# A change to a kernel

A Trainium2 kernel in raw Bass. Each change is traced through the code before it is run; then its result is given, and at the end why.

## The inputs

From the reference program:

~~~python
kernel_name = 'mk_xattn_ffn_d1_seqx_r8_7d802f'
~~~

The reference program's inputs, by name, type and shape:

~~~text
x: float32 [8, 56, 128]
ctx_768: float32 [8, 1500, 96]
L0_xattn_Wq: float32 [128, 512]
L0_xattn_Wk: float32 [96, 512]
L0_xattn_Wv: float32 [96, 512]
L0_xattn_Wout: float32 [512, 128]
L0_xattn_bout: float32 [128]
L0_ffn_clip_x: float32 [1]
L0_ffn_clip_down: float32 [1]
L0_ffn_w_gate: float32 [352, 128]
L0_ffn_w_up: float32 [352, 128]
L0_ffn_w_down: float32 [128, 352]
~~~

## The kernel

This version passes the check below. Parts that the changes do not touch are left out, as marked.

~~~python
import concourse.bass as bass
from concourse import mybir
from contextlib import ExitStack
F32 = mybir.dt.float32
F32R = mybir.dt.float32r
BF16 = mybir.dt.bfloat16
I8 = mybir.dt.int8
ACT = mybir.ActivationFunctionType
ALU = mybir.AluOpType
AX = mybir.AxisListType
B, S, D = 8, 56, 128
M, C = 1500, 96
H, DH = 8, 64
F = 352
KT = 125
T = M // KT
HQ = H * S
G = 4
GQ = HQ // G
MC = 500
NM = M // MC
CHUNKS = G * NM
PAIRS = B // 2
TOK = 2 * S
ALLTOK = B * S
LAG = 3
LO_POOL = tuple(range(0, T, 2))
LO_DVE = tuple(range(1, T, 2))
HALF_T = T // 2
THIRD_T = T // 3
FIRST_CHUNK_PLAN = (0, 0, 1, 1, 1, 1, 2, 2, 2, 2)
FULL_HEADS = 3
HP = H // 2
RING = 4
SCALE = DH ** -0.5
EPS = 1e-5
QMAX = 127.0
QUARTERS = [slice(0, ALLTOK // 4), slice(ALLTOK // 4, ALLTOK // 2)]
HALVES = [slice(0, ALLTOK // 2), slice(ALLTOK // 2, ALLTOK)]
FT = [(0, 128), (128, 128), (256, 96)]
def chunks_at(b, t):
    if t >= T - 2:
        return [(b + 2, t - (T - 2))] if b + 2 < B else []
    if b + 1 >= B:
        return []
    if b == 0:
        return [(1, c) for c in range(sum(FIRST_CHUNK_PLAN[:t]), sum(FIRST_CHUNK_PLAN[:t + 1]))]
    return [(b + 1, t + 2)]
def lo_before(n, tiles):
    return len(tiles) * (n // T) + sum(t < n % T for t in tiles)
def program(nc, x_d, ctxT_d, ctx_d, wqkT_d, wvT_d, wout_d, misc_d, wg_d, wu_d, wd_d, out_d):
    stack = ExitStack()
    with stack:
        def sb(name, shape, dt=F32):
            return stack.enter_context(nc.sbuf_tensor(name, shape, dt))
        def ps(name, cols=512, dt=F32):
            return stack.enter_context(nc.psum_tensor(name, [128, cols], dt))
        def sem(name):
            return stack.enter_context(nc.semaphore(name))
        ident = sb("ident", [128, 128])
# ... lines 61 to 63 left out
        wqk = sb("wqk", [D, 2, HP, C])
# ... lines 65 to 68 left out
        x_in = sb("x_in", [TOK, PAIRS, D])
        xb = sb("xb", [TOK, PAIRS, D])
        stats = sb("stats", [TOK, PAIRS, 6])
        mv = sb("mv", [TOK, PAIRS, 2])
        rstd = sb("rstd", [TOK, PAIRS])
# ... lines 74 to 76 left out
        xn = sb("xn", [TOK, PAIRS, D])
        xnT = sb("xnT", [D, ALLTOK])
# ... lines 79 to 86 left out
        q_hi = sb("q_hi", [C + 1, B, HQ], F32R)
        q_lo = sb("q_lo", [C, B, HQ], F32R)
        ctxT_in = [sb(f"ctxT_in{p}", [C, M]) for p in range(2)]
        ctxT_hi = [sb(f"ctxT_hi{p}", [C + 1, M], F32R) for p in range(3)]
        ctxT_lo = [sb(f"ctxT_lo{p}", [C, M], F32R) for p in range(2)]
        ctx_in = [sb(f"ctx_in{p}", [KT, T, C]) for p in range(2)]
# ... lines 93 to 95 left out
        maxima = [sb(f"maxima{p}", [GQ, G]) for p in range(2)]
        e_full = sb("e_full", [KT, RING, HQ])
# ... lines 98 to 119 left out
        silu = sb("silu", [128, 3, ALLTOK])
        up2 = sb("up2", [96, ALLTOK])
        h_flat = sb("h_flat", [128, 3 * ALLTOK + 1])
        hh = h_flat[:, 0:3 * ALLTOK].rearrange("p (f i) -> p f i", i=ALLTOK)
# ... lines 124 to 127 left out
        x1T, y = sb("x1T", [D, ALLTOK]), sb("y", [D, ALLTOK])
        warm = sb("warm", [1, 2])
        filler = sb("filler", [128, 1], BF16)
        q_full = [buf[0:C, j, S:ALLTOK] for buf in (silu, hh) for j in range(3)]
        p_sw = ps("p_sw", 2 * 512)
        p_m = ps("p_m", NM * 512)
        p_n = ps("p_n", NM * 512)
        p_s = [p_sw[:, 512 * i:512 * i + 512] for i in range(2)]
        p_mb = [p_m[:, 512 * i:512 * i + 512] for i in range(NM)]
        p_nb = [p_n[:, 512 * i:512 * i + 512] for i in range(NM)]
        p_o, p_x = p_nb[0:2], p_nb[2]
        q_banks = [p_s[0], p_s[1], p_s[0], p_s[1], p_mb[0], p_mb[1], p_mb[2], p_o[1]]
        qk_banks = [p_s, p_nb[0:2], p_s, p_s]
        first_q = [p_x[0:C, 0:GQ], p_x[0:C, GQ:2 * GQ], p_s[1][0:C, 0:GQ], p_s[1][0:C, GQ:2 * GQ]]
        g_banks = [p_s[0], p_s[1], p_x]
        g0_banks = [p_x, p_s[0], p_o[1]]
        u2_banks = [p_mb[2], p_o[0]]
# ... lines 145 to 163 left out
        ctx_loaded = [sem(f"ctx_loaded{p}") for p in range(2)]
        norm_half = [sem(f"norm_half{k}") for k in range(2)]
        max_moved = [sem(f"max_moved{p}") for p in range(2)]
        block = stack.enter_context(nc.Block())
        def key_piece(k):
            return slice(k * MC, (k + 1) * MC)
        def wait_ctxT_hi(eng, b, k):
            if b == 0 and k == 0:
                eng.wait_ge(s.ctxT0_hi_made, 1)
            elif b == 0:
                eng.wait_ge(s.ctxT0_rest_made, k)
            elif b == 1:
                eng.wait_ge(s.ctxT1_hi_made, k + 1)
            else:
                eng.wait_ge(s.ctxT_hi_made, NM * (b - 2) + k + 1)
        def wait_ctxT_lo(eng, b):
            if b == 0:
                eng.wait_ge(s.first_ctxT_lo_made, NM)
            else:
                eng.wait_ge(s.ctxT_lo_made, NM * b)
        def wait_ctxT_in(eng, b):
            if b % 2:
                eng.wait_ge(ctxT_loaded[1], 16 * (b // 2 + 1))
            else:
                eng.wait_ge(ctxT_loaded[0], 16 * (b // 2))
        @block.sync
        def _(sp):
            def load_ctxT(b):
                sp.dma_start(ctxT_in[b % 2][:, :], ctxT_d[b, :, :]).then_inc(ctxT_loaded[b % 2], 16)
            def load_ctx(b):
                sp.dma_start(ctx_in[b % 2][:, :, :].rearrange("k t c -> k (t c)"), ctx_d[b, :, :])\
                    .then_inc(ctx_loaded[b % 2], 16)
            def move_max(b, g):
                sp.wait_ge(s.max_made, G * (b - 1) + g + 1)
                sp.dma_start(q_hi[C:C + 1, b, g * GQ:(g + 1) * GQ].bitcast(F32),
                             maxima[b % 2][:, g:g + 1]).then_inc(max_moved[b % 2], 16)
            sp.dma_start(x_in[:, 0, :], x_d[:, 0, :]).then_inc(s.x0_loaded, 16)
            sp.dma_start(wqkT[:, 0, :], wqkT_d[:, 0, :]).then_inc(qk_loaded[0], 16)
            for k in range(NM):
                sp.dma_start(ctxT_in[0][:, key_piece(k)], ctxT_d[0, :, key_piece(k)]).then_inc(first_ctxT_loaded[k], 16)
            sp.dma_start(wqkT[:, 2:HP, :], wqkT_d[:, 2:HP, :]).then_inc(qk_loaded[2], 16)
            sp.wait_ge(first_ctxT_loaded[1], 16)
            load_ctxT(1)
            load_ctx(0)
            sp.wait_ge(s.minus_made, 1)
            for p in range(1, 3):
                sp.dma_start(ctxT_hi[p][C:C + 1, :].bitcast(F32), ctxT_hi[0][C:C + 1, :].bitcast(F32)).then_inc(s.minus_copied, 16)
            for g in range(G - 2):
                sp.wait_ge(s.first_max_made, g + 1)
                sp.dma_start(q_hi[C:C + 1, 0, g * GQ:(g + 1) * GQ].bitcast(F32), maxima[0][:, g:g + 1])\
                    .then_inc(max_moved[0], 16)
            wait_ctxT_lo(sp, 0)
            load_ctx(1)
            load_ctxT(2)
            sp.dma_start(wvT[:, :, :], wvT_d).then_inc(s.vo_loaded, 16)
            sp.dma_start(wout[:, :, :], wout_d).then_inc(s.vo_loaded, 16)
            sp.dma_start(misc[:, :], misc_d).then_inc(s.misc_loaded, 16)
            sp.dma_start(wg[:, 0:2, :], wg_d[0:256, :].rearrange("(t p) h -> p t h", p=128)).then_inc(s.ffn_loaded, 16)
            sp.dma_start(wg[0:96, 2, :], wg_d[256:F, :]).then_inc(s.ffn_loaded, 16)
            sp.dma_start(wu[:, 0:2, :], wu_d[0:256, :].rearrange("(t p) h -> p t h", p=128)).then_inc(s.ffn_loaded, 16)
            sp.dma_start(wu[0:96, 2, :], wu_d[256:F, :]).then_inc(s.ffn_loaded, 16)
            sp.dma_start(wd[:, :], wd_d).then_inc(s.ffn_loaded, 16)
# ... lines 226 to 238 left out
        def _(pool):
# ... lines 240 to 246 left out
            for p in range(2):
                pool.memset(ctx_hi[p][:, :, C:D].bitcast(F32), 1.0).then_inc(s.ones_made, 1)
                pool.wait_ge(s.ones_made, p + 1)
            pool.wait_ge(s.ln0_step, 3)
            pool.tensor_tensor(rstd[:, 0:1], veps[:, 0:1], minus_half[:, 0:1], ALU.pow).then_inc(s.pow_made, 1)
            pool.wait_ge(s.pow_made, 1)
            pool.wait_ge(s.ln_step, 3)
            pool.tensor_tensor(rstd[:, 1:PAIRS], veps[:, 1:PAIRS], minus_half[:, 1:PAIRS], ALU.pow)\
                .then_inc(s.pow_made, 1)
            pool.wait_ge(s.pow_made, 2)
            pool.wait_ge(s.shift_made, 1)
            pool.wait_ge(s.ctxT0_hi_made, 1)
            pool.wait_ge(s.ctxT0_rest_made, 2)
            for k in range(NM):
                pool.tensor_tensor(ctxT_lo[0][:, key_piece(k)], ctxT_in[0][:, key_piece(k)], ctxT_hi[0][0:C, key_piece(k)],
                                   ALU.subtract).then_inc(s.first_ctxT_lo_made, 1)
            pool.wait_ge(s.first_q_full_made, 3)
            pool.tensor_tensor(q_lo[:, 0, :], e_full[0:C, 0, :], q_hi[0:C, 0, :], ALU.subtract)\
                .then_inc(s.first_q_lo_made, 1)
            pool.wait_ge(s.first_q_lo_made, 1)
            pool.wait_ge(ctx_loaded[0], 16)
            pool.tensor_copy(ctx_hi[0][:, :, 0:C], ctx_in[0][:, :, :]).then_inc(s.first_ctx_hi_made, 1)
            pool.wait_ge(s.first_ctx_hi_made, 1)
            def split_q_lo(h):
                pool.wait_ge(s.q_full_made, h + 1)
                pool.tensor_tensor(q_lo[:, 1:B, h * S:(h + 1) * S],
                                   q_full[h].rearrange("p (b i) -> p b i", i=S),
                                   q_hi[0:C, 1:B, h * S:(h + 1) * S], ALU.subtract).then_inc(s.q_lo_made, 1)
                pool.wait_ge(s.q_lo_made, h + 1)
            def split_ctxT_lo(b, k):
                wait_ctxT_hi(pool, b, k)
                if k == 0 and b >= 2:
                    pool.wait_ge(s.scored, T * (b - 1))
                pool.tensor_tensor(ctxT_lo[b % 2][:, key_piece(k)], ctxT_in[b % 2][:, key_piece(k)],
                                   ctxT_hi[b % 3][0:C, key_piece(k)], ALU.subtract).then_inc(s.ctxT_lo_made, 1)
                pool.wait_ge(s.ctxT_lo_made, NM * (b - 1) + k + 1)
            def split_ctx_lo(b, k):
                if b:
                    pool.wait_ge(s.ctx_hi_made, 2 * (b - 1) + (1 if k == 0 else 2))
                if k == 0 and b >= 2:
                    pool.wait_ge(s.pv_done, T * (b - 1))
                tiles = slice(k * THIRD_T, (k + 1) * THIRD_T)
                pool.tensor_tensor(ctx_lo[b % 2][:, tiles, :], ctx_in[b % 2][:, tiles, :], ctx_hi[b % 2][:, tiles, 0:C],
                                   ALU.subtract).then_inc(s.ctx_lo_made, 1)
                pool.wait_ge(s.ctx_lo_made, 3 * b + k + 1)
            for k in range(3):
                split_ctx_lo(0, k)
            for n in range(T * B):
                b, t = divmod(n, T)
# ... lines 296 to 298 left out
                    pool.tensor_tensor(e_lo[:, k, :], e_full[:, k, :], e_hi[:, k, :], ALU.subtract)\
                        .then_inc(s.lo_made, 1)
                    pool.wait_ge(s.lo_made, lo_before(n + 1, LO_POOL))
                if b == 0 and t in (0, 2, 4):
                    split_q_lo(t // 2)
                if b == 0 and t in (5, 7, 9):
                    split_ctxT_lo(1, (t - 5) // 2)
                if b == 0 and t == T - 1:
# ... lines 307 to 355 left out
        def _(act):
            act.wait_ge(s.warm_made, 1)
            act.activation(warm[:, :], warm[:, :], ACT.Exp)
            act.dma_start(x_in[:, 1:PAIRS, :], x_d[:, 1:PAIRS, :]).then_inc(s.x_loaded, 16)
            act.dma_start(wqkT[:, 1, :], wqkT_d[:, 1, :]).then_inc(qk_loaded[1], 16)
            def copy_wqk(j, banks):
                act.wait_ge(s.wqk_made, j + 1)
                act.activation(wqk[:, :, j, :], banks[:, 0:1024].rearrange("d (k c) -> d k c", k=2)[:, :, 0:C], ACT.Copy)\
                    .then_inc(s.wqk_copied, 1)
            def split_first_q(g):
                act.wait_ge(s.first_q_made, g + 1)
                act.activation(q_hi[0:C, 0, g * GQ:(g + 1) * GQ], first_q[g], ACT.Copy).then_inc(s.first_q_hi_made, 1)
                act.activation(e_full[0:C, 0, g * GQ:(g + 1) * GQ], first_q[g], ACT.Copy).then_inc(s.first_q_full_made, 1)
            copy_wqk(0, p_sw)
            act.wait_ge(s.xnT_made, 1)
            act.activation(xnT[:, 0:TOK], p_mb[2][:, 0:TOK], ACT.Copy, scale=-0.5).then_inc(s.xnT_copied, 1)
            split_first_q(0)
            copy_wqk(1, p_n)
            act.wait_ge(s.shift_made, 1)
            for p in (1, 2):
                act.activation(xn[:, p, :], x_in[:, p, :], ACT.Identity, bias=nt[:, p:p + 1], scale=rstd[:, p:p + 1])\
                    .then_inc(s.xn_made, 1)
            split_first_q(1)
            act.wait_ge(s.wqk_made, 3)
            act.activation(wqk[:, :, 2:HP, :].rearrange("d k j c -> d k (j c)"),
                           p_sw[:, 0:1024].rearrange("d (k c) -> d k c", k=2)[:, :, 0:2 * C], ACT.Copy).then_inc(s.wqk_copied, 1)
            act.wait_ge(s.first_q_made, G)
            act.activation(q_hi[0:C, 0, 2 * GQ:HQ], p_s[1][0:C, 0:2 * GQ], ACT.Copy).then_inc(s.first_q_hi_made, 2)
            act.wait_ge(s.xnT_made, 2)
            act.activation(xnT[:, TOK:ALLTOK], p_s[0][:, 0:ALLTOK - TOK], ACT.Copy, scale=-0.5).then_inc(s.xnT_copied, 1)
            act.activation(e_full[0:C, 0, 2 * GQ:HQ], p_s[1][0:C, 0:2 * GQ], ACT.Copy).then_inc(s.first_q_full_made, 1)
            def row_copy():
                act.wait_ge(s.row_made, 1)
                act.activation(q_hi[C:C + 1, 0, 2 * GQ:HQ], p_mb[2][C:C + 1, 2 * GQ:HQ], ACT.Copy).then_inc(max_moved[0], 32)
            def split_q(h):
                q_psum = q_banks[h][0:C, S:ALLTOK]
                act.wait_ge(s.q_made, h + 1)
                act.activation(q_hi[0:C, 1:B, h * S:(h + 1) * S], q_psum.rearrange("p (b i) -> p b i", i=S), ACT.Copy)\
                    .then_inc(s.q_hi_made, 1)
                if h < FULL_HEADS:
                    act.activation(q_full[h], q_psum, ACT.Copy).then_inc(s.q_full_made, 1)
            def ctxT1_hi(k):
                if k == 0:
                    wait_ctxT_in(act, 1)
                act.activation(ctxT_hi[1][0:C, key_piece(k)], ctxT_in[1][:, key_piece(k)], ACT.Copy)\
                    .then_inc(s.ctxT1_hi_made, 1)
            for h in range(2):
                split_q(h)
                ctxT1_hi(h)
            split_q(2)
            split_q(3)
            row_copy()
            split_q(4)
            def split_ctxT_hi(b, k):
                if k == 0:
                    wait_ctxT_in(act, b)
                    if b >= 3:
                        act.wait_ge(s.scored, T * (b - 2))
                act.activation(ctxT_hi[b % 3][0:C, key_piece(k)], ctxT_in[b % 2][:, key_piece(k)], ACT.Copy)\
                    .then_inc(s.ctxT_hi_made, 1)
            def split_ctx_hi(b, k):
                if k == 0:
                    act.wait_ge(ctx_loaded[b % 2], 16 * (b // 2 + 1))
                    if b >= 2:
                        act.wait_ge(s.pv_done, T * (b - 1))
                tiles = slice(k * HALF_T, (k + 1) * HALF_T)
                act.activation(ctx_hi[b % 2][:, tiles, 0:C], ctx_in[b % 2][:, tiles, :], ACT.Copy)\
                    .then_inc(s.ctx_hi_made, 1)
            for n in range(T * B):
                b, t = divmod(n, T)
                k = n % RING
                if b == 0 and t in (1, 2, 3):
                    split_q(4 + t)
                if b == 1 and t == 2:
                    act.wait_ge(s.misc_loaded, 16)
                    act.activation(sig127[:, :], misc[:, D:D + 2], ACT.Exp, scale=-1.0).then_inc(s.clip_exp, 1)
                act.wait_ge(s.scored, n + 1)
                if n >= RING:
                    act.wait_ge(s.pv_done, n - RING + 1)
# ... lines 435 to 439 left out
                else:
# ... lines 441 to 445 left out
                    if n == LO_DVE[0]:
                        act.wait_ge(s.first_max_made, G)
                    else:
                        act.wait_ge(s.lo_dve_made, lo_before(n, LO_DVE))
                    if n == T + 9:
                        act.wait_ge(s.wvo_copied, 2)
                    act.activation(p_x[0:KT, 0:HQ], p_s[n % 2][0:KT, 0:HQ], ACT.Exp, scale=SCALE)\
                        .then_inc(s.exp_made, 1)
                if n == 0:
                    ctxT1_hi(2)
                if t in (3, 6) and b + 1 < B:
                    split_ctx_hi(b + 1, t // 3 - 1)
                if t in (4, 7, 10) and b + 2 < B:
# ... lines 459 to 500 left out
            act.wait_ge(s.h8_made, 1)
            act.activation(hq[:, 1, :], h8[:, 1, :], ACT.Copy).then_inc(s.h1_quantised, 1)
            act.wait_ge(s.y_step, 3)
            act.dma_start(out_d[:, HALVES[1]], y[:, HALVES[1]]).then_inc(s.out_stored, 16)
        @block.vector
        def _(dve):
            dve.memset(filler[:, :], 0.0).then_inc(s.filler_made, 1)
            dve.memset(warm[:, :], 0.0).then_inc(s.warm_made, 1)
            dve.memset(ctxT_hi[0][C:C + 1, :].bitcast(F32), -1.0).then_inc(s.minus_made, 1)
            dve.memset(hh[96:128, 2, :], 0.0)
            dve.memset(wmax[:, :], 1.0).then_inc(s.w_step, 1)
            dve.wait_ge(s.x0_loaded, 16)
            dve.bn_stats(stats[:, 0, :], x_in[:, 0, :]).then_inc(s.ln0_step, 1)
            dve.wait_ge(s.ln0_step, 1)
            dve.bn_aggr(mv[:, 0, :], stats[:, 0, :]).then_inc(s.ln0_step, 1)
            dve.wait_ge(s.ln0_step, 2)
            dve.tensor_scalar(veps[:, 0:1], mv[:, 0, 1:2], EPS, None, ALU.add).then_inc(s.ln0_step, 1)
            dve.wait_ge(s.x_loaded, 16)
            for p in range(1, PAIRS):
# ... lines 520 to 537 left out
            dve.wait_ge(first_ctxT_loaded[0], 16)
            dve.tensor_copy(ctxT_hi[0][0:C, key_piece(0)], ctxT_in[0][:, key_piece(0)]).then_inc(s.ctxT0_hi_made, 1)
            for k in range(1, NM):
                dve.wait_ge(first_ctxT_loaded[k], 16)
                dve.tensor_copy(ctxT_hi[0][0:C, key_piece(k)], ctxT_in[0][:, key_piece(k)]).then_inc(s.ctxT0_rest_made, 1)
            dve.wait_ge(s.ln_step, 3)
            dve.wait_ge(s.pow_made, 2)
            newton(dve, rstd[:, 1:PAIRS], nt[:, 1:PAIRS], veps[:, 1:PAIRS], s.ln_step, 3)
            dve.scalar_tensor_tensor(nt[:, 1:PAIRS], mv[:, 1:PAIRS, 0], -1.0, rstd[:, 1:PAIRS], ALU.mult, ALU.mult)\
                .then_inc(s.shift_made, 1)
            dve.tensor_scalar(xn[:, 3, :], x_in[:, 3, :], mv[:, 3, 0:1], rstd[:, 3:4], ALU.subtract, ALU.mult).then_inc(s.xn3_made, 1)
            def first_max(g):
                dve.wait_ge(s.max_scored, NM * (g + 1))
                banks = (p_m, p_n)[g % 2][0:GQ, :].rearrange("p (k c) -> p k c", k=NM)
                dve.reduce_max(maxima[0][:, g:g + 1], banks[:, :, 0:MC], AX.XY).then_inc(s.first_max_made, 1)
            def split_q_lo(h):
                dve.wait_ge(s.q_hi_made, h + 1)
                heads_q = slice(h * S, (h + 1) * S)
                dve.tensor_tensor(q_lo[:, 1:B, heads_q],
                                  q_banks[h][0:C, S:ALLTOK].rearrange("p (b i) -> p b i", i=S),
                                  q_hi[0:C, 1:B, heads_q], ALU.subtract).then_inc(s.last_q_lo_made, 1)
            def chunk(b, c):
                dve.wait_ge(s.max_scored, CHUNKS * b + c + 1)
                dve.reduce_max(chunk_max[:, c // NM, c % NM:c % NM + 1], p_mb[c % NM][0:GQ, 0:MC], AX.X)\
                    .then_inc(s.chunk_max_made, 1)
            def group(b, g):
                dve.wait_ge(s.chunk_max_made, CHUNKS * (b - 1) + NM * g + NM)
                dve.reduce_max(maxima[b % 2][:, g:g + 1], chunk_max[:, g, :], AX.X).then_inc(s.max_made, 1)
            for g in range(G):
                first_max(g)
            def e_lo_from_psum(n):
                k = n % RING
                dve.wait_ge(s.exp_made, 2 * n + 2)
                dve.tensor_tensor(e_lo[:, k, :], p_x[0:KT, 0:HQ], e_hi[:, k, :], ALU.subtract).then_inc(s.lo_dve_made, 1)
# ... lines 572 to 596 left out
                def columns(k, cols, blocks, heads):
                    dve.transpose(den_t[:, cols], p_o[1][C:128, cols]).then_inc(step[k], 1)
                def invert():
                    for k in range(2):
                        dve.wait_ge(step[k], 1)
                    dve.reciprocal(inv_t[0:32, :], den_t[:, :].rearrange("p (k j) -> p k j", j=32)[:, :, 0]).then_inc(s.inverted, 1)
# ... lines 603 to 643 left out
            def layernorm2(p):
                dve.tensor_scalar(x1_now[:, :], x1_now[:, :], mv2[:, 0:1], None, ALU.subtract)\
                    .then_inc(s.x_centred, 1)
                dve.wait_ge(s.pow2_made, 4 * p + 4)
                dve.wait_ge(s.x_centred, p + 1)
                dve.tensor_scalar(xh[:, p, :], x1_now[:, :], rstd2[:, :], -0.5, ALU.mult, ALU.mult).then_inc(s.xh_made, 1)
# ... lines 650 to 672 left out
                        dve.tensor_copy(q, w8[0:w.shape[0], cols]).then_inc(s.w_quantised, 1)
            for b in range(B):
                if b == 0:
                    split_q_lo(3)
                    split_q_lo(4)
                for t in range(T):
                    n = T * b + t
                    at = chunks_at(b, t)
                    for nb, c in at:
                        chunk(nb, c)
                        if c % NM == NM - 1:
                            group(nb, c // NM)
                    if b == 0 and t in (1, 2, 3):
                        split_q_lo(4 + t)
                    if n and (n - 1) % T in LO_DVE:
                        e_lo_from_psum(n - 1)
                    if b == 1 and t == 8:
# ... lines 690 to 800 left out
        def _(pe):
            def busy(n, bank, cols=512):
                for _ in range(n):
                    pe.matmul(bank[:, 0:cols], filler[:, :].to_broadcast([128, 128]),
                              filler[:, :].to_broadcast([128, cols]), start=True, stop=True)
# ... lines 806 to 823 left out
            def first_max_chunks(g):
                pe.wait_ge(s.first_q_hi_made, g + 1)
                if g >= 2:
                    pe.wait_ge(s.first_max_made, g - 1)
                for k in range(NM):
                    if g == 1 and k == 2:
                        pe.wait_ge(s.first_q_full_made, 2)
                    if g == 0:
                        wait_ctxT_hi(pe, 0, k)
                    pe.matmul((p_mb, p_nb)[g % 2][k][0:GQ, 0:MC], q_hi[0:C, 0, g * GQ:(g + 1) * GQ],
                              ctxT_hi[0][0:C, key_piece(k)], start=True, stop=True).then_inc(s.max_scored, 1)
            def max_chunk(b, c):
                g, k = c // NM, c % NM
                if g == 0:
                    wait_ctxT_hi(pe, b, k)
                if b == 1 and k == 0:
                    pe.wait_ge(s.q_hi_made, 2 * g + 2)
                if b == 1 and c < 3:
                    pe.wait_ge(s.last_q_lo_made, c + 2)
                done = CHUNKS * (b - 1) + c - NM + 1
                if done > 0:
                    pe.wait_ge(s.chunk_max_made, done)
                pe.matmul(p_mb[k][0:GQ, 0:MC], q_hi[0:C, b, g * GQ:(g + 1) * GQ],
                          ctxT_hi[b % 3][0:C, key_piece(k)], start=True, stop=True).then_inc(s.max_scored, 1)
            def scores(n):
                b, t = divmod(n, T)
                if t == 0:
                    wait_ctxT_lo(pe, b)
                    if b == 0:
                        pe.wait_ge(s.first_q_lo_made, 1)
                        pe.wait_ge(s.q_full_made, FULL_HEADS)
                if n == 1:
                    pe.wait_ge(s.last_q_lo_made, 1)
                if n >= 2:
                    pe.wait_ge(s.exp_made, 2 * (n - 1))
                keys = slice(t * KT, (t + 1) * KT)
                o = p_s[n % 2][0:KT, 0:HQ]
                pe.matmul(o, ctxT_lo[b % 2][:, keys], q_hi[0:C, b, :], start=True, stop=False)
                pe.matmul(o, ctxT_hi[b % 3][0:C, keys], q_lo[:, b, :], start=False, stop=False)
                if t == 0:
                    pe.wait_ge(max_moved[b % 2], 16 * G * (b // 2 + 1))
                pe.matmul(o, ctxT_hi[b % 3][:, keys], q_hi[:, b, :], start=False, stop=True).then_inc(s.scored, 1)
            def weighted(n):
                b, t = divmod(n, T)
                k, o = n % RING, p_o[b % 2]
                if t == 0:
                    if b == 1:
                        pe.wait_ge(s.last_q_lo_made, H - FULL_HEADS)
                    elif b >= 2:
                        pe.wait_ge(s.attn_made, b - 1)
                    if b in (3, 5):
                        pe.wait_ge(s.x1_made, (b - 1) // 2)
                    if b == 2:
                        pe.wait_ge(s.wvo_copied, 2)
                if t % THIRD_T == 0:
                    pe.wait_ge(s.ctx_lo_made, 3 * b + t // THIRD_T + 1)
                pe.wait_ge(s.exp_made, 2 * n + 1)
                pe.matmul(o[:, 0:HQ], ctx_hi[b % 2][:, t, :], e_hi[:, k, :], start=(t == 0), stop=False,
                          skip_group_check=True)
                pe.matmul(o[0:C, 0:HQ], ctx_lo[b % 2][:, t, :], e_hi[:, k, :], start=False, stop=False,
                          skip_group_check=True)
                if t in LO_POOL:
                    pe.wait_ge(s.lo_made, lo_before(n, LO_POOL) + 1)
                else:
                    pe.wait_ge(s.lo_dve_made, lo_before(n, LO_DVE) + 1)
                pe.matmul(o[:, 0:HQ], ctx_hi[b % 2][:, t, :], e_lo[:, k, :], start=False, stop=(t == T - 1),
                          skip_group_check=True).then_inc(s.pv_done, 1)
            def project(p):
                pe.wait_ge(s.attn_made, 2 * p + 2)
                for h in range(H):
                    last = pe.matmul(p_o[1][0:TOK, 0:D], attn[:, h, :, :].rearrange("c b i -> c (b i)"), wvo[:, h % 2, h // 2, :],
                                     start=(h == 0), stop=(h == H - 1))
                last.then_inc(s.projected, 1)
# ... lines 897 to 912 left out
            def weights_vo():
                pe.wait_ge(s.vo_loaded, 32)
                pe.wait_ge(s.attn_made, 1)
                pe.wait_ge(s.lo_dve_made, lo_before(T + 9, LO_DVE))
                for j in range(HP):
                    for k, bank in enumerate((p_o[0], p_x)):
                        rows = slice(k * DH, (k + 1) * DH)
                        last = pe.matmul(bank[0:C, j * D:(j + 1) * D], wvT[rows, j, :], wout[rows, j, :],
                                         start=True, stop=True)
                last.then_inc(s.wvo_made, 1)
            def transpose_weights(k):
                o = p_mb[k].bitcast(BF16)
                for f, (f0, fn) in enumerate(FT):
                    if k < 2:
                        last = pe.transpose(o[:, f0:f0 + fn], (wg_q, wu_q)[k][0:fn, f, :], ident16[0:fn, 0:fn])
                    else:
                        last = pe.transpose(o[0:fn, f * D:(f + 1) * D], wd_q[:, f0:f0 + fn], ident16[:, :])
                last.then_inc(s.wT_made, 1)
            def query(h):
                if h == 0:
                    pe.wait_ge(s.xnT_copied, 2)
                elif h == 1:
                    pe.wait_ge(s.first_q_full_made, 3)
                elif h < 4:
                    pe.wait_ge(s.q_full_made, h - 1)
                elif h < 6:
                    pe.wait_ge(s.first_max_made, G - 1)
                else:
                    pe.wait_ge(s.first_max_made, G)
                pe.matmul(q_banks[h][0:C, S:ALLTOK], wqk[:, h % 2, h // 2, :], xnT[:, S:ALLTOK], start=True, stop=True)\
                    .then_inc(s.q_made, 1)
            def row(g):
                return pe.matmul(p_mb[2][C:C + 1, g * GQ:(g + 1) * GQ], maxima[0][:, g:g + 1], ident[0:GQ, 0:GQ],
                                 start=True, stop=True)
            def first_queries(g):
                for k in range(2):
                    last = pe.matmul(first_q[g][:, k * S:(k + 1) * S], wqk[:, k, g, :], xnT[:, 0:S], start=True, stop=True)
                last.then_inc(s.first_q_made, 1)
            pe.wait_ge(s.wqk_copied, 1)
            pe.wait_ge(s.xnT_copied, 1)
            first_queries(0)
            weights_qk(1).then_inc(s.wqk_made, 1)
# ... lines 955 to 965 left out
            pe.wait_ge(s.xn_made, 2)
            pe.wait_ge(s.xn3_made, 1)
            for p in range(1, PAIRS):
                last = pe.transpose(p_s[0][:, (p - 1) * TOK:p * TOK], xn[:, p, :], ident[0:TOK, 0:TOK])
            last.then_inc(s.xnT_made, 1)
            first_max_chunks(2)
            query(0)
            first_max_chunks(3)
            query(1)
            query(2)
            query(3)
            pe.wait_ge(s.first_max_made, G - 1)
            row(2)
            pe.wait_ge(s.ones_made, 2)
            pe.wait_ge(s.minus_made, 1)
            pe.wait_ge(s.first_max_made, G)
            row(3).then_inc(s.row_made, 1)
            query(4)
            for n in range(T * B):
                b, t = divmod(n, T)
                if n == T:
                    pe.wait_ge(s.q_lo_made, FULL_HEADS)
                    pe.wait_ge(s.last_q_lo_made, H - FULL_HEADS)
                    pe.wait_ge(s.minus_copied, 32)
                scores(n)
                for nb, c in chunks_at(b, t):
                    max_chunk(nb, c)
                if b in (2, 4) and t == 8:
                    project((b - 2) // 2)
                if b == 0 and t < 3:
                    query(5 + t)
                if b == 1 and t == 9:
                    weights_vo()
                if n >= LAG:
# ... lines 1000 to 1031 left out
            def gate(f):
                f0, fn = FT[f]
                pe.matmul(g_banks[f][0:fn, 0:ALLTOK], wgT[:, f0:f0 + fn], xq[:, :], start=True, stop=True)\
                    .then_inc(s.gate_made, 1)
            def up(f):
                f0, fn = FT[f]
                pe.matmul(u_banks[f][0:fn, 0:ALLTOK], wuT[:, f0:f0 + fn], xq[:, :], start=True, stop=True)\
                    .then_inc(s.up_made, 1)
# ... lines 1040 to 1066 left out
def newton(dve, r, t, v, step, n):
    dve.tensor_tensor(t, r, r, ALU.mult).then_inc(step, 1)
    dve.wait_ge(step, n + 1)
    dve.tensor_tensor(t, t, v, ALU.mult).then_inc(step, 1)
    dve.wait_ge(step, n + 2)
    dve.scalar_tensor_tensor(r, t, 3.0, r, ALU.subtract, ALU.mult).then_inc(step, 1)
    dve.wait_ge(step, n + 3)
def newton_one(dve, r, t, v, step, n):
    dve.scalar_tensor_tensor(t, r, r, v, ALU.mult, ALU.mult).then_inc(step, 1)
    dve.wait_ge(step, n + 1)
    dve.scalar_tensor_tensor(r, t, 3.0, r, ALU.subtract, ALU.mult).then_inc(step, 1)
    dve.wait_ge(step, n + 2)
def kernel(x, ctx_768, L0_xattn_Wq, L0_xattn_Wk, L0_xattn_Wv, L0_xattn_Wout, L0_xattn_bout,
# ... lines 1080 to 1101 left out
    args = [nc.dram_tensor(k, v.shape, mybir.dt.from_np(v.dtype), kind="ExternalInput").ap() for k, v in arrays.items()]
    out = nc.dram_tensor("out_d", (D, ALLTOK), F32, kind="ExternalOutput").ap()
# ... lines 1104 to 1108 left out
~~~

## The check

Each version is built for the chip and then run in the instruction-level simulator with its race detector on. The run must end, and the outputs must be finite and agree with the reference within bounds. A version can fail by a data race, a semaphore race, a deadlock, NaN or inf, wrong values, a read of memory that it has not written, or a refusal by the build. The simulator fills memory that was never written with NaN and refuses most reads of bytes that still belong to an earlier tile.

## Change 1, to the kernel above

~~~diff
--- before.py
+++ after.py
@@ -29,12 +29,14 @@
 HALF_T = T // 2
 THIRD_T = T // 3
 FIRST_CHUNK_PLAN = (0, 0, 1, 1, 1, 1, 2, 2, 2, 2)
-FULL_HEADS = 3
+FULL_HEADS = 2
+LOOP_QUERIES = (0, 1, 3, 5)
 HP = H // 2
 RING = 4
 SCALE = DH ** -0.5
 EPS = 1e-5
 QMAX = 127.0
+CTX_ROWS = (slice(0, 112), slice(112, KT))
 QUARTERS = [slice(0, ALLTOK // 4), slice(ALLTOK // 4, ALLTOK // 2)]
 HALVES = [slice(0, ALLTOK // 2), slice(ALLTOK // 2, ALLTOK)]
 FT = [(0, 128), (128, 128), (256, 96)]
@@ -128,7 +130,7 @@
         x1T, y = sb("x1T", [D, ALLTOK]), sb("y", [D, ALLTOK])
         warm = sb("warm", [1, 2])
         filler = sb("filler", [128, 1], BF16)
-        q_full = [buf[0:C, j, S:ALLTOK] for buf in (silu, hh) for j in range(3)]
+        q_full = [buf[0:C, j, TOK:ALLTOK] for buf in (silu, hh) for j in range(3)]
         p_sw = ps("p_sw", 2 * 512)
         p_m = ps("p_m", NM * 512)
         p_n = ps("p_n", NM * 512)
@@ -136,9 +138,10 @@
         p_mb = [p_m[:, 512 * i:512 * i + 512] for i in range(NM)]
         p_nb = [p_n[:, 512 * i:512 * i + 512] for i in range(NM)]
         p_o, p_x = p_nb[0:2], p_nb[2]
-        q_banks = [p_s[0], p_s[1], p_s[0], p_s[1], p_mb[0], p_mb[1], p_mb[2], p_o[1]]
+        q_banks = [p_s[1], p_s[0], p_mb[0], p_mb[1], p_o[1], p_mb[2], p_o[1], p_o[1]]
         qk_banks = [p_s, p_nb[0:2], p_s, p_s]
-        first_q = [p_x[0:C, 0:GQ], p_x[0:C, GQ:2 * GQ], p_s[1][0:C, 0:GQ], p_s[1][0:C, GQ:2 * GQ]]
+        first_q = [bank[0:C, 2 * TOK * k:2 * TOK * (k + 1)] for bank in (p_x, p_s[1]) for k in range(2)]
+        row_banks = [p_s[0], p_mb[2]]
         g_banks = [p_s[0], p_s[1], p_x]
         g0_banks = [p_x, p_s[0], p_o[1]]
         u2_banks = [p_mb[2], p_o[0]]
@@ -165,6 +168,10 @@
         norm_half = [sem(f"norm_half{k}") for k in range(2)]
         max_moved = [sem(f"max_moved{p}") for p in range(2)]
         block = stack.enter_context(nc.Block())
+        def pair0(tile, heads):
+            return tile[0:C, 0:2, heads.start * S:heads.stop * S].rearrange("p b (h i) -> p h b i", i=S)
+        def by_batch(bank):
+            return bank.rearrange("p (h b i) -> p h b i", b=2, i=S)
         def key_piece(k):
             return slice(k * MC, (k + 1) * MC)
         def wait_ctxT_hi(eng, b, k):
@@ -191,8 +198,9 @@
             def load_ctxT(b):
                 sp.dma_start(ctxT_in[b % 2][:, :], ctxT_d[b, :, :]).then_inc(ctxT_loaded[b % 2], 16)
             def load_ctx(b):
-                sp.dma_start(ctx_in[b % 2][:, :, :].rearrange("k t c -> k (t c)"), ctx_d[b, :, :])\
-                    .then_inc(ctx_loaded[b % 2], 16)
+                for rows in CTX_ROWS:
+                    sp.dma_start(ctx_in[b % 2][rows, :, :].rearrange("k t c -> k (t c)"), ctx_d[b, rows, :])\
+                        .then_inc(ctx_loaded[b % 2], 16)
             def move_max(b, g):
                 sp.wait_ge(s.max_made, G * (b - 1) + g + 1)
                 sp.dma_start(q_hi[C:C + 1, b, g * GQ:(g + 1) * GQ].bitcast(F32),
@@ -208,10 +216,6 @@
             sp.wait_ge(s.minus_made, 1)
             for p in range(1, 3):
                 sp.dma_start(ctxT_hi[p][C:C + 1, :].bitcast(F32), ctxT_hi[0][C:C + 1, :].bitcast(F32)).then_inc(s.minus_copied, 16)
-            for g in range(G - 2):
-                sp.wait_ge(s.first_max_made, g + 1)
-                sp.dma_start(q_hi[C:C + 1, 0, g * GQ:(g + 1) * GQ].bitcast(F32), maxima[0][:, g:g + 1])\
-                    .then_inc(max_moved[0], 16)
             wait_ctxT_lo(sp, 0)
             load_ctx(1)
             load_ctxT(2)
@@ -247,6 +251,8 @@
             for p in range(2):
                 pool.memset(ctx_hi[p][:, :, C:D].bitcast(F32), 1.0).then_inc(s.ones_made, 1)
                 pool.wait_ge(s.ones_made, p + 1)
+            pool.memset(hh[96:128, 2, :], 0.0).then_inc(s.ones_made, 1)
+            pool.wait_ge(s.ones_made, 3)
             pool.wait_ge(s.ln0_step, 3)
             pool.tensor_tensor(rstd[:, 0:1], veps[:, 0:1], minus_half[:, 0:1], ALU.pow).then_inc(s.pow_made, 1)
             pool.wait_ge(s.pow_made, 1)
@@ -255,23 +261,26 @@
                 .then_inc(s.pow_made, 1)
             pool.wait_ge(s.pow_made, 2)
             pool.wait_ge(s.shift_made, 1)
+            pool.tensor_scalar(xn[:, 3, :], x_in[:, 3, :], mv[:, 3, 0:1], rstd[:, 3:4], ALU.subtract, ALU.mult).then_inc(s.xn3_made, 1)
             pool.wait_ge(s.ctxT0_hi_made, 1)
             pool.wait_ge(s.ctxT0_rest_made, 2)
             for k in range(NM):
                 pool.tensor_tensor(ctxT_lo[0][:, key_piece(k)], ctxT_in[0][:, key_piece(k)], ctxT_hi[0][0:C, key_piece(k)],
                                    ALU.subtract).then_inc(s.first_ctxT_lo_made, 1)
             pool.wait_ge(s.first_q_full_made, 3)
-            pool.tensor_tensor(q_lo[:, 0, :], e_full[0:C, 0, :], q_hi[0:C, 0, :], ALU.subtract)\
-                .then_inc(s.first_q_lo_made, 1)
-            pool.wait_ge(s.first_q_lo_made, 1)
-            pool.wait_ge(ctx_loaded[0], 16)
+            def split_first_q_lo(b):
+                pool.tensor_tensor(q_lo[:, b, :], e_full[0:C, b, :], q_hi[0:C, b, :], ALU.subtract)\
+                    .then_inc(s.first_q_lo_made, 1)
+                pool.wait_ge(s.first_q_lo_made, b + 1)
+            split_first_q_lo(0)
+            pool.wait_ge(ctx_loaded[0], 32)
             pool.tensor_copy(ctx_hi[0][:, :, 0:C], ctx_in[0][:, :, :]).then_inc(s.first_ctx_hi_made, 1)
             pool.wait_ge(s.first_ctx_hi_made, 1)
             def split_q_lo(h):
                 pool.wait_ge(s.q_full_made, h + 1)
-                pool.tensor_tensor(q_lo[:, 1:B, h * S:(h + 1) * S],
+                pool.tensor_tensor(q_lo[:, 2:B, h * S:(h + 1) * S],
                                    q_full[h].rearrange("p (b i) -> p b i", i=S),
-                                   q_hi[0:C, 1:B, h * S:(h + 1) * S], ALU.subtract).then_inc(s.q_lo_made, 1)
+                                   q_hi[0:C, 2:B, h * S:(h + 1) * S], ALU.subtract).then_inc(s.q_lo_made, 1)
                 pool.wait_ge(s.q_lo_made, h + 1)
             def split_ctxT_lo(b, k):
                 wait_ctxT_hi(pool, b, k)
@@ -289,7 +298,7 @@
                 pool.tensor_tensor(ctx_lo[b % 2][:, tiles, :], ctx_in[b % 2][:, tiles, :], ctx_hi[b % 2][:, tiles, 0:C],
                                    ALU.subtract).then_inc(s.ctx_lo_made, 1)
                 pool.wait_ge(s.ctx_lo_made, 3 * b + k + 1)
-            for k in range(3):
+            for k in range(2):
                 split_ctx_lo(0, k)
             for n in range(T * B):
                 b, t = divmod(n, T)
@@ -299,8 +308,12 @@
                     pool.tensor_tensor(e_lo[:, k, :], e_full[:, k, :], e_hi[:, k, :], ALU.subtract)\
                         .then_inc(s.lo_made, 1)
                     pool.wait_ge(s.lo_made, lo_before(n + 1, LO_POOL))
-                if b == 0 and t in (0, 2, 4):
-                    split_q_lo(t // 2)
+                if n == 2:
+                    split_ctx_lo(0, 2)
+                if n == 3:
+                    split_first_q_lo(1)
+                if n in (4, 8):
+                    split_q_lo(n // 4 - 1)
                 if b == 0 and t in (5, 7, 9):
                     split_ctxT_lo(1, (t - 5) // 2)
                 if b == 0 and t == T - 1:
@@ -364,33 +377,37 @@
                     .then_inc(s.wqk_copied, 1)
             def split_first_q(g):
                 act.wait_ge(s.first_q_made, g + 1)
-                act.activation(q_hi[0:C, 0, g * GQ:(g + 1) * GQ], first_q[g], ACT.Copy).then_inc(s.first_q_hi_made, 1)
-                act.activation(e_full[0:C, 0, g * GQ:(g + 1) * GQ], first_q[g], ACT.Copy).then_inc(s.first_q_full_made, 1)
+                heads = slice(2 * g, 2 * g + 2)
+                act.activation(pair0(q_hi, heads), by_batch(first_q[g]), ACT.Copy).then_inc(s.first_q_hi_made, 1)
+                act.activation(pair0(e_full, heads), by_batch(first_q[g]), ACT.Copy).then_inc(s.first_q_full_made, 1)
             copy_wqk(0, p_sw)
             act.wait_ge(s.xnT_made, 1)
             act.activation(xnT[:, 0:TOK], p_mb[2][:, 0:TOK], ACT.Copy, scale=-0.5).then_inc(s.xnT_copied, 1)
             split_first_q(0)
             copy_wqk(1, p_n)
-            act.wait_ge(s.shift_made, 1)
-            for p in (1, 2):
+            def normalised(p):
                 act.activation(xn[:, p, :], x_in[:, p, :], ACT.Identity, bias=nt[:, p:p + 1], scale=rstd[:, p:p + 1])\
                     .then_inc(s.xn_made, 1)
             split_first_q(1)
             act.wait_ge(s.wqk_made, 3)
             act.activation(wqk[:, :, 2:HP, :].rearrange("d k j c -> d k (j c)"),
                            p_sw[:, 0:1024].rearrange("d (k c) -> d k c", k=2)[:, :, 0:2 * C], ACT.Copy).then_inc(s.wqk_copied, 1)
+            act.wait_ge(s.shift_made, 1)
+            normalised(1)
+            normalised(2)
             act.wait_ge(s.first_q_made, G)
-            act.activation(q_hi[0:C, 0, 2 * GQ:HQ], p_s[1][0:C, 0:2 * GQ], ACT.Copy).then_inc(s.first_q_hi_made, 2)
+            act.activation(pair0(q_hi, slice(4, H)), by_batch(p_s[1][0:C, 0:HQ]), ACT.Copy).then_inc(s.first_q_hi_made, 2)
             act.wait_ge(s.xnT_made, 2)
             act.activation(xnT[:, TOK:ALLTOK], p_s[0][:, 0:ALLTOK - TOK], ACT.Copy, scale=-0.5).then_inc(s.xnT_copied, 1)
-            act.activation(e_full[0:C, 0, 2 * GQ:HQ], p_s[1][0:C, 0:2 * GQ], ACT.Copy).then_inc(s.first_q_full_made, 1)
-            def row_copy():
-                act.wait_ge(s.row_made, 1)
-                act.activation(q_hi[C:C + 1, 0, 2 * GQ:HQ], p_mb[2][C:C + 1, 2 * GQ:HQ], ACT.Copy).then_inc(max_moved[0], 32)
+            act.activation(pair0(e_full, slice(4, H)), by_batch(p_s[1][0:C, 0:HQ]), ACT.Copy).then_inc(s.first_q_full_made, 1)
+            def row_copy(k):
+                cols = slice(2 * k * GQ, 2 * (k + 1) * GQ)
+                act.wait_ge(s.row_made, k + 1)
+                act.activation(q_hi[C:C + 1, 0, cols], row_banks[k][C:C + 1, cols], ACT.Copy).then_inc(max_moved[0], 32)
             def split_q(h):
-                q_psum = q_banks[h][0:C, S:ALLTOK]
+                q_psum = q_banks[h][0:C, TOK:ALLTOK]
                 act.wait_ge(s.q_made, h + 1)
-                act.activation(q_hi[0:C, 1:B, h * S:(h + 1) * S], q_psum.rearrange("p (b i) -> p b i", i=S), ACT.Copy)\
+                act.activation(q_hi[0:C, 2:B, h * S:(h + 1) * S], q_psum.rearrange("p (b i) -> p b i", i=S), ACT.Copy)\
                     .then_inc(s.q_hi_made, 1)
                 if h < FULL_HEADS:
                     act.activation(q_full[h], q_psum, ACT.Copy).then_inc(s.q_full_made, 1)
@@ -399,13 +416,12 @@
                     wait_ctxT_in(act, 1)
                 act.activation(ctxT_hi[1][0:C, key_piece(k)], ctxT_in[1][:, key_piece(k)], ACT.Copy)\
                     .then_inc(s.ctxT1_hi_made, 1)
-            for h in range(2):
+            row_copy(0)
+            ctxT1_hi(0)
+            for h in range(3):
                 split_q(h)
-                ctxT1_hi(h)
-            split_q(2)
+            row_copy(1)
             split_q(3)
-            row_copy()
-            split_q(4)
             def split_ctxT_hi(b, k):
                 if k == 0:
                     wait_ctxT_in(act, b)
@@ -415,7 +431,7 @@
                     .then_inc(s.ctxT_hi_made, 1)
             def split_ctx_hi(b, k):
                 if k == 0:
-                    act.wait_ge(ctx_loaded[b % 2], 16 * (b // 2 + 1))
+                    act.wait_ge(ctx_loaded[b % 2], 32 * (b // 2 + 1))
                     if b >= 2:
                         act.wait_ge(s.pv_done, T * (b - 1))
                 tiles = slice(k * HALF_T, (k + 1) * HALF_T)
@@ -424,8 +440,8 @@
             for n in range(T * B):
                 b, t = divmod(n, T)
                 k = n % RING
-                if b == 0 and t in (1, 2, 3):
-                    split_q(4 + t)
+                if b == 0 and t - 1 in LOOP_QUERIES:
+                    split_q(4 + LOOP_QUERIES.index(t - 1))
                 if b == 1 and t == 2:
                     act.wait_ge(s.misc_loaded, 16)
                     act.activation(sig127[:, :], misc[:, D:D + 2], ACT.Exp, scale=-1.0).then_inc(s.clip_exp, 1)
@@ -451,8 +467,8 @@
                         act.wait_ge(s.wvo_copied, 2)
                     act.activation(p_x[0:KT, 0:HQ], p_s[n % 2][0:KT, 0:HQ], ACT.Exp, scale=SCALE)\
                         .then_inc(s.exp_made, 1)
-                if n == 0:
-                    ctxT1_hi(2)
+                if n in (0, 2):
+                    ctxT1_hi(1 + n // 2)
                 if t in (3, 6) and b + 1 < B:
                     split_ctx_hi(b + 1, t // 3 - 1)
                 if t in (4, 7, 10) and b + 2 < B:
@@ -507,7 +523,6 @@
             dve.memset(filler[:, :], 0.0).then_inc(s.filler_made, 1)
             dve.memset(warm[:, :], 0.0).then_inc(s.warm_made, 1)
             dve.memset(ctxT_hi[0][C:C + 1, :].bitcast(F32), -1.0).then_inc(s.minus_made, 1)
-            dve.memset(hh[96:128, 2, :], 0.0)
             dve.memset(wmax[:, :], 1.0).then_inc(s.w_step, 1)
             dve.wait_ge(s.x0_loaded, 16)
             dve.bn_stats(stats[:, 0, :], x_in[:, 0, :]).then_inc(s.ln0_step, 1)
@@ -545,7 +560,6 @@
             newton(dve, rstd[:, 1:PAIRS], nt[:, 1:PAIRS], veps[:, 1:PAIRS], s.ln_step, 3)
             dve.scalar_tensor_tensor(nt[:, 1:PAIRS], mv[:, 1:PAIRS, 0], -1.0, rstd[:, 1:PAIRS], ALU.mult, ALU.mult)\
                 .then_inc(s.shift_made, 1)
-            dve.tensor_scalar(xn[:, 3, :], x_in[:, 3, :], mv[:, 3, 0:1], rstd[:, 3:4], ALU.subtract, ALU.mult).then_inc(s.xn3_made, 1)
             def first_max(g):
                 dve.wait_ge(s.max_scored, NM * (g + 1))
                 banks = (p_m, p_n)[g % 2][0:GQ, :].rearrange("p (k c) -> p k c", k=NM)
@@ -553,9 +567,9 @@
             def split_q_lo(h):
                 dve.wait_ge(s.q_hi_made, h + 1)
                 heads_q = slice(h * S, (h + 1) * S)
-                dve.tensor_tensor(q_lo[:, 1:B, heads_q],
-                                  q_banks[h][0:C, S:ALLTOK].rearrange("p (b i) -> p b i", i=S),
-                                  q_hi[0:C, 1:B, heads_q], ALU.subtract).then_inc(s.last_q_lo_made, 1)
+                dve.tensor_tensor(q_lo[:, 2:B, heads_q],
+                                  q_banks[h][0:C, TOK:ALLTOK].rearrange("p (b i) -> p b i", i=S),
+                                  q_hi[0:C, 2:B, heads_q], ALU.subtract).then_inc(s.last_q_lo_made, 1)
             def chunk(b, c):
                 dve.wait_ge(s.max_scored, CHUNKS * b + c + 1)
                 dve.reduce_max(chunk_max[:, c // NM, c % NM:c % NM + 1], p_mb[c % NM][0:GQ, 0:MC], AX.X)\
@@ -673,8 +687,8 @@
                         dve.tensor_copy(q, w8[0:w.shape[0], cols]).then_inc(s.w_quantised, 1)
             for b in range(B):
                 if b == 0:
+                    split_q_lo(2)
                     split_q_lo(3)
-                    split_q_lo(4)
                 for t in range(T):
                     n = T * b + t
                     at = chunks_at(b, t)
@@ -682,8 +696,8 @@
                         chunk(nb, c)
                         if c % NM == NM - 1:
                             group(nb, c // NM)
-                    if b == 0 and t in (1, 2, 3):
-                        split_q_lo(4 + t)
+                    if b == 0 and t - 1 in LOOP_QUERIES:
+                        split_q_lo(4 + LOOP_QUERIES.index(t - 1))
                     if n and (n - 1) % T in LO_DVE:
                         e_lo_from_psum(n - 1)
                     if b == 1 and t == 8:
@@ -836,33 +850,34 @@
                 g, k = c // NM, c % NM
                 if g == 0:
                     wait_ctxT_hi(pe, b, k)
-                if b == 1 and k == 0:
+                if b == 2 and k == 0:
                     pe.wait_ge(s.q_hi_made, 2 * g + 2)
                 if b == 1 and c < 3:
-                    pe.wait_ge(s.last_q_lo_made, c + 2)
+                    pe.wait_ge(s.last_q_lo_made, (1, 2, 4)[c])
                 done = CHUNKS * (b - 1) + c - NM + 1
                 if done > 0:
                     pe.wait_ge(s.chunk_max_made, done)
                 pe.matmul(p_mb[k][0:GQ, 0:MC], q_hi[0:C, b, g * GQ:(g + 1) * GQ],
                           ctxT_hi[b % 3][0:C, key_piece(k)], start=True, stop=True).then_inc(s.max_scored, 1)
-            def scores(n):
+            def scores_lo(n):
                 b, t = divmod(n, T)
                 if t == 0:
                     wait_ctxT_lo(pe, b)
                     if b == 0:
                         pe.wait_ge(s.first_q_lo_made, 1)
                         pe.wait_ge(s.q_full_made, FULL_HEADS)
-                if n == 1:
-                    pe.wait_ge(s.last_q_lo_made, 1)
                 if n >= 2:
                     pe.wait_ge(s.exp_made, 2 * (n - 1))
                 keys = slice(t * KT, (t + 1) * KT)
                 o = p_s[n % 2][0:KT, 0:HQ]
                 pe.matmul(o, ctxT_lo[b % 2][:, keys], q_hi[0:C, b, :], start=True, stop=False)
                 pe.matmul(o, ctxT_hi[b % 3][0:C, keys], q_lo[:, b, :], start=False, stop=False)
+            def scores_hi(n):
+                b, t = divmod(n, T)
                 if t == 0:
                     pe.wait_ge(max_moved[b % 2], 16 * G * (b // 2 + 1))
-                pe.matmul(o, ctxT_hi[b % 3][:, keys], q_hi[:, b, :], start=False, stop=True).then_inc(s.scored, 1)
+                pe.matmul(p_s[n % 2][0:KT, 0:HQ], ctxT_hi[b % 3][:, t * KT:(t + 1) * KT], q_hi[:, b, :], start=False, stop=True)\
+                    .then_inc(s.scored, 1)
             def weighted(n):
                 b, t = divmod(n, T)
                 k, o = n % RING, p_o[b % 2]
@@ -930,23 +945,23 @@
                 last.then_inc(s.wT_made, 1)
             def query(h):
                 if h == 0:
-                    pe.wait_ge(s.xnT_copied, 2)
+                    pe.wait_ge(s.first_q_full_made, 3)
                 elif h == 1:
-                    pe.wait_ge(s.first_q_full_made, 3)
+                    pe.wait_ge(max_moved[0], 32)
                 elif h < 4:
-                    pe.wait_ge(s.q_full_made, h - 1)
-                elif h < 6:
                     pe.wait_ge(s.first_max_made, G - 1)
-                else:
+                elif h == 4:
                     pe.wait_ge(s.first_max_made, G)
-                pe.matmul(q_banks[h][0:C, S:ALLTOK], wqk[:, h % 2, h // 2, :], xnT[:, S:ALLTOK], start=True, stop=True)\
+                elif h >= 6:
+                    pe.wait_ge(s.last_q_lo_made, 2 * h - 9)
+                pe.matmul(q_banks[h][0:C, TOK:ALLTOK], wqk[:, h % 2, h // 2, :], xnT[:, TOK:ALLTOK], start=True, stop=True)\
                     .then_inc(s.q_made, 1)
             def row(g):
-                return pe.matmul(p_mb[2][C:C + 1, g * GQ:(g + 1) * GQ], maxima[0][:, g:g + 1], ident[0:GQ, 0:GQ],
+                return pe.matmul(row_banks[g // 2][C:C + 1, g * GQ:(g + 1) * GQ], maxima[0][:, g:g + 1], ident[0:GQ, 0:GQ],
                                  start=True, stop=True)
             def first_queries(g):
                 for k in range(2):
-                    last = pe.matmul(first_q[g][:, k * S:(k + 1) * S], wqk[:, k, g, :], xnT[:, 0:S], start=True, stop=True)
+                    last = pe.matmul(first_q[g][:, k * TOK:(k + 1) * TOK], wqk[:, k, g, :], xnT[:, 0:TOK], start=True, stop=True)
                 last.then_inc(s.first_q_made, 1)
             pe.wait_ge(s.wqk_copied, 1)
             pe.wait_ge(s.xnT_copied, 1)
@@ -969,31 +984,39 @@
                 last = pe.transpose(p_s[0][:, (p - 1) * TOK:p * TOK], xn[:, p, :], ident[0:TOK, 0:TOK])
             last.then_inc(s.xnT_made, 1)
             first_max_chunks(2)
+            pe.wait_ge(s.xnT_copied, 2)
+            pe.wait_ge(s.first_max_made, 2)
+            row(0)
+            row(1).then_inc(s.row_made, 1)
             query(0)
             first_max_chunks(3)
             query(1)
             query(2)
-            query(3)
+            pe.wait_ge(s.ones_made, 2)
+            pe.wait_ge(s.minus_made, 1)
+            scores_lo(0)
             pe.wait_ge(s.first_max_made, G - 1)
             row(2)
-            pe.wait_ge(s.ones_made, 2)
-            pe.wait_ge(s.minus_made, 1)
             pe.wait_ge(s.first_max_made, G)
             row(3).then_inc(s.row_made, 1)
-            query(4)
+            query(3)
             for n in range(T * B):
                 b, t = divmod(n, T)
                 if n == T:
+                    pe.wait_ge(s.first_q_lo_made, 2)
+                    pe.wait_ge(s.minus_copied, 32)
+                if n == 2 * T:
                     pe.wait_ge(s.q_lo_made, FULL_HEADS)
                     pe.wait_ge(s.last_q_lo_made, H - FULL_HEADS)
-                    pe.wait_ge(s.minus_copied, 32)
-                scores(n)
+                if n:
+                    scores_lo(n)
+                scores_hi(n)
                 for nb, c in chunks_at(b, t):
                     max_chunk(nb, c)
                 if b in (2, 4) and t == 8:
                     project((b - 2) // 2)
-                if b == 0 and t < 3:
-                    query(5 + t)
+                if b == 0 and t in LOOP_QUERIES:
+                    query(4 + LOOP_QUERIES.index(t))
                 if b == 1 and t == 9:
                     weights_vo()
                 if n >= LAG:
~~~

### Trace

1. Hunks in the diff's order.
- Constants: `FULL_HEADS` 3→2, new `LOOP_QUERIES`, `CTX_ROWS`.
- `q_full` narrows to columns 112:448. `q_banks` changes. `first_q` slots become 224 columns wide. New `row_banks`, `pair0`, `by_batch`.
- sync: `load_ctx` becomes two DMAs (`ctx_loaded` +32); the maxima DMAs of batch 0 are removed.
- pool: takes the `hh` memset (`ones_made` 3) and the `xn` pair 3 op; `split_first_q_lo(b)`; `q_lo` splits over 2:B; third `split_ctx_lo` moved to n=2.
- act: pair copies, `xn` moved later, `row_copy(k)`, new order of `split_q` and `ctxT1_hi`.
- vector: two ops removed, heads 2 to 7 split here.
- tensor: new waits, `scores` cut into `scores_lo` and `scores_hi`, queries at t=0,1,3,5.

2. Shapes. S=56, TOK=112, HQ=448, GQ=112. `first_q[g]` is 2·112=224 columns, so two fill 448 of a 512-column bank. `first_queries(g)` puts head 2g+k, both batches, at `k * TOK`, the order (h, b, i) that `by_batch` reads. `pair0` gives p, h, b, i with the same sizes: [96,2,2,56], or [96,4,2,56] for `slice(4, H)`. `xnT[:, 0:TOK]` is pair 0, copied before `wait_ge(s.xnT_copied, 1)` passes. Counts: `first_q_hi_made` 1+1+2=4, `first_q_full_made` 1+1+1=3, matching their waits.

3. Is `e_full` slot 1 overwritten before pool reads it at n=3? Slot is n % 4, and pool subtracts `e_full` for even t only (`LO_POOL`); odd n goes to `p_x`. T=12 is even, so the ring uses slots 0 and 2. The exact Exp lines for even n are left out, but the printed odd branch targets `p_x`. Slot 0 is read by `split_first_q_lo(0)`, and `scores_lo(0)` waits `first_q_lo_made` 1 before any Exp can start. Batch 1's `q_lo` is first read at n=12 behind `wait_ge(s.first_q_lo_made, 2)`.

4. `first_q` banks. Parts of lines 955 to 965 are left out. `first_queries(1)` shares `p_x` with the slot ACT reads in `split_first_q(0)`; it needs weights from `copy_wqk(1, p_n)`, issued after that read on ACT's FIFO. The unchanged omitted wait cannot be quoted, but the wider slot does not change which bank is shared. `first_max_chunks(1)` enters `p_x` at k=2 after `first_q_full_made` 2.

5. `p_s[0]`: transposes, then `row(0)`, `row(1)`, `query(1)`, `scores_lo(0)`. The rows follow `xnT_copied` 2 and `first_max_made` 2. `query(1)` waits `max_moved[0]` 32, given only by `row_copy(0)`, since `row_copy(1)` is later on ACT. `scores_lo(0)` waits `q_full_made` 2; head 1's q_full copy is the last reader of `p_s[0]`, and head 1 is below `FULL_HEADS`. `p_s[1]`: `query(0)` waits `first_q_full_made` 3; `scores_lo(1)` is behind the same `q_full_made` 2. The removed `n == 1` wait guarded head 3 there, which now uses `p_mb[1]`.

6. Is the group opened by `scores_lo(0)` harmed before `scores_hi(0)`? Between them go `row(2)`, `row(3)` to `p_mb[2]` and `query(3)` to `p_mb[1]`. The Trainium skill's PSUM page has `first_mm` clear bits only in its own bank and written quadrants, so `p_s[0]` keeps its partial sum. For later n the two halves are adjacent.

7. Other query banks. Heads 2 and 3 use `p_mb[0]`, `p_mb[1]` after `first_max_made` 3 (group 2 read `p_m`). Head 4 uses `p_o[1]` after 4. Head 5 uses `p_mb[2]` with no own wait; at n=1 `scores_hi(0)` has already waited 64, so `row_copy(1)` has read it. Heads 6 and 7 reuse `p_o[1]` after `last_q_lo_made` 3 and 5. DVE counts head 2→1, 3→2, 4→3, 5→4, 6→5, 7→6, so head 4 and head 6 are drained respectively. DVE waits `q_hi_made` first, so ACT's reads are covered. `weighted(12)` on `p_o[1]` waits 6.

8. Chunks. The plan gives chunk 0 at t=2, 1 at t=3, 2 at t=4, 3 at t=5, then two per trip. Waits (1, 2, 4) correspond to heads 2, 3, 5 in `p_mb[0..2]`. Batch 1's `q_hi` comes from pair 0, seen through `first_q_hi_made` 4. Batch 2 begins at t=10 and waits `q_hi_made` 2g+2. At n=24 PE waits `q_lo_made` 2 and `last_q_lo_made` 6; pool splits at n=4 and 8 provide the 2.

9. Deadlock through the loop? Before it, ACT does `row_copy(0)`, heads 0 to 2, `row_copy(1)`, head 3; PE issues rows 0,1, queries 0,1,2, `scores_lo(0)`, rows 2,3, query 3. `scores_lo(0)` needs heads 0,1 split and pool's subtraction, neither behind rows 2,3. DVE finishes `first_max(3)` before `split_q_lo(2)`.
PE n=3: `query(6)` needs count 3, made at DVE t=1 from ACT n=1 and PE n=0. PE n=4: chunk 2 needs 4, made at DVE t=2 after chunk 0. PE n=5: `query(7)` needs 5, made at DVE t=4 after chunk 2 of PE n=4; ACT splits head 6 at the top of n=4, before its `scored` and `pv_done` waits. At n=3 ACT needs `lo_dve_made` 1, from DVE t=2. Head 7 is split at ACT n=6. No cycle.

10. `ctxT1_hi`: pieces 0 before the loop, 1 at n=0, 2 at n=2; chunks 1 and 2 need them at t=3 and 4. `ctx_lo_made` 3 is first needed by tile t=8 and is made at pool n=2, in order 1,2,3.

11. `ctx_in` split: rows 0:112 and 112:125 cover KT=125. Waits become 32 and `32 * (b // 2 + 1)`. The wait is for the full sum. Later reloads sit in omitted sync lines.

12. Removed maxima DMAs: `max_moved[0]` is 32+32=64, equal to 16·G. For batch 2, four DMAs raise it to 128. Does starting DMA use at 64 matter? The DMA page says a DMA semaphore must be 0 at first DMA use; here ACT adds 64 before `move_max(2, 0)`. The counts remain exact, since `move_max` for batch 2 follows chunks issued after the 64 wait. Whether a check enforces that rule is unknown, leaving a small doubt. The row now rounds to F32R for all groups; one shift per query cancels in the softmax.

13. Moved pool ops: `hh[96:128, 2, :]` is SBUF, ordered to DVE through `pow_made`, which pool raises afterwards. `xn` pair 3 follows `shift_made`, raised after newton finished `rstd`; both pointer scalars are fp32 in SBUF. PE still waits `xn3_made` and `xn_made` 2. On ACT, the `shift_made` wait precedes both normalisations; DVE's path to it does not need PE's later work as printed. `ones_made` reaches 3 with a wait after each.

14. Weighing: no fault was followed to a failure. The riskiest new access is `scores_lo(0)` overwriting `p_s[0]`, closed by `pe.wait_ge(s.q_full_made, FULL_HEADS)`; next is `p_o[1]` reuse, closed by `2 * h - 9`. Omitted PE lines and the mixed semaphore leave some doubt. A pass is forecast.

Verdict before the run: it passes the check (chance of passing: 85 in 100).

### Result

The version passed the check. It also gave the right result on a Trainium2 chip.

## Why change 1 passed

A near version failed with a data race:

~~~text
RaceCondition: Serialization hazard (Pool instruction with Q7 core 0 writing SBUF partitions 96-111 then Pool instruction with Q7 core 6 writing SBUF partitions 96-111): the earlier instruction is Pool instruction #11 and engine Pool is only synchronized with Pool instructions through #10 when the current instruction issues; two Q7 cores both reading, or both writing, the same 16 SBUF partitions at the same time can corrupt data and hang the Pool engine (seen on trn2 hardware). Make the Pool engine wait for the earlier instruction's completion before it issues the current one.
Earlier instruction:
[cut]
~~~

From that version to this one:

~~~diff
--- before.py
+++ after.py
@@ -252,5 +252,6 @@
                 pool.memset(ctx_hi[p][:, :, C:D].bitcast(F32), 1.0).then_inc(s.ones_made, 1)
                 pool.wait_ge(s.ones_made, p + 1)
-            pool.memset(hh[96:128, 2, :], 0.0)
+            pool.memset(hh[96:128, 2, :], 0.0).then_inc(s.ones_made, 1)
+            pool.wait_ge(s.ones_made, 3)
             pool.wait_ge(s.ln0_step, 3)
             pool.tensor_tensor(rstd[:, 0:1], veps[:, 0:1], minus_half[:, 0:1], ALU.pow).then_inc(s.pow_made, 1)
~~~

The easiest place to break was the memset that moved from Vector to Pool, `pool.memset(hh[96:128, 2, :], 0.0)`. By the message its Q7 cores count from start partition 96, so core 0 writes partitions 96 to 111. The next Pool compute instruction, the `pow` on `rstd[:, 0:1]`, covers 112 partitions from 0, so its core 6 writes 96 to 111.

The near version has no increment or wait on that memset, and its message names exactly this: core 0, then core 6, on 96-111, with Pool synchronised only through #10 while the earlier instruction is #11. The message is cut before it prints the instructions, but the memset is the only one that the repair makes Pool wait for, and that `pow` is the next Pool compute instruction after it. `pool.wait_ge(s.ln0_step, 3)` between them waits for Vector, not for Pool.

This version adds `.then_inc(s.ones_made, 1)` and `pool.wait_ge(s.ones_made, 3)`. On the other side, the `ctx_hi` memsets are already finished through `pool.wait_ge(s.ones_made, p + 1)`. The deciding rule, that two cores must not write the same 16 partitions at once, comes from the message. The Trainium skill's GPSIMD page agrees that consecutive Pool instructions are no barrier between cores.

In the kernel before the change Vector did this memset, so this memset did not bring a second map to Pool there. The version also gave the right result on a chip.

The trace in hindsight. No step decided on the real danger. Step 13 came closest with "`ones_made` reaches 3 with a wait after each", a true count, but it did not say why Pool needs that wait: start 96 against start 0. Step 14 ranked `p_s[0]` and `p_o[1]` as riskiest; their closures recount correctly (`2 * h - 9` gives 3 and 5, after heads 4 and 6).

The result settles step 12's doubt about ACT adding 64 to `max_moved[0]` before the batch 2 DMAs, for this kernel and check. Step 4 rested on left-out PE lines, and step 11 left the later reloads unseen.

To carry over. When a Pool instruction with a start partition other than 0 is put among Pool instructions that start at 0, check that a completion wait stands on both sides of it wherever their partitions overlap.
